# A change to a kernel

A Trainium2 kernel in raw Bass. Each change is traced through the code before it is run; then its result is given, and at the end why.

## The kernel

This version passes the check below. Parts that the changes do not touch are left out, as marked.

~~~python
from contextlib import ExitStack, contextmanager
import concourse.bass as bass
import concourse.mybir as mybir
F32 = mybir.dt.float32
BF16 = mybir.dt.bfloat16
I32 = mybir.dt.int32
U8 = mybir.dt.uint8
FP8 = mybir.dt.float8e4
ALU = mybir.AluOpType
ACT = mybir.ActivationFunctionType
AX = mybir.AxisListType.X
P = 128
N = 12500
E = 412500
# ... lines 15 to 35 left out
QUAD = 4
# ... lines 37 to 50 left out
HE = 1024
TL = HE // P
HS = -(-E // HE)
SUB = HE // 2
SUBS = 2 * HS
# ... lines 56 to 60 left out
RB = 8
W5, SC = 5 * C + 2, 2 * C + 2
# ... lines 63 to 67 left out
PARTS = GC // GB
# ... lines 69 to 77 left out
DONE = (HS - RB - (HS - RB) % RB - DONE_LAG * RB) // RB
DONE_PEEL = RB + (HS - RB) % RB + DONE_LAG * RB
HG = JG // 2
BLK2 = BLK + SLOTS + 8
J0 = 2 * DONE
JL = J - J0
assert 0 < DONE < PAIRS - 1 and JL > 1 and HS - RB > DONE_PEEL
CLEARS = 101
LONE_AT = (HS - 1) % RB
LONE_FIRST = LONE_AT + RB
LONES = (HS - LONE_FIRST + RB - 1) // RB
LONE_QUEUES = 8
PEEL = DONE_PEEL + 2 * RB
ACT_FROM, ACT_TURNS, ACT_AHEAD = DONE_PEEL + RB, 14, 19
# ... lines 92 to 98 stand in the diff
Z = T * C // CLEARS
class Chunk:
    def __init__(self, r, place, ring=NB, twice=0):
        self.r, self.place, self.ring, self.twice = r, place, ring, twice
        self.c = r * ring + place
        self.b, self.b2 = place % ring, place % 2
        self.turn = r + place // ring
        self.turn2 = r * (ring // 2) + place // 2
        self.turn4 = r * (ring // 4) + place // 4
        self.fifth = r * (ring // 5) + place // 5
    def before(self):
        return Chunk(self.r, self.place - 1, self.ring)
    def back(self, k):
        return Chunk(self.r, self.place - k, self.ring, self.twice)
def chunks(eng, body, total=CH, ring=NB, more=0):
    peel = ring + (total - ring) % ring + more * ring
    for c in range(peel):
        body(Chunk(0, c, ring))
    with eng.Fori(0, (total - peel) // ring) as r:
        for j in range(ring):
            body(Chunk(r, peel + j, ring))
def double_turns(eng, body, total, peel):
    assert (total - peel) % (2 * RB) == 0
    for c in range(peel):
        body(Chunk(0, c, RB))
    with eng.Fori(0, (total - peel) // (2 * RB)) as r:
        for j in range(2 * RB):
            body(Chunk(2 * r, peel + j, RB, r))
def early(h, n):
    return isinstance(h.c, int) and h.c < n
# ... lines 129 to 137 left out
class Chain:
    def __init__(self, eng, sem):
        self.eng, self.sem, self.base, self.n = eng, sem, 0, 0
    def link(self, ins):
        self.n += 1
        ins.then_inc(self.sem, 1)
        self.eng.wait_ge(self.sem, self.base + self.n)
    def at(self, base):
        self.base, self.n = base, 0
def build_program(nc, x, src, dst, nvec, fWh, fbh, fWo, fbo, flw, flb, aWh, abh, aWo, abo, alw, alb, out):
    scratch = lambda name, shape, dt=F32: nc.dram_tensor(name, shape, dt).ap()
# ... lines 149 to 154 left out
    T4 = scratch("table", (NP, ROW))
# ... lines 156 to 158 left out
    A = scratch("adjacency", (DP * P, WROW), U8)
    DST = scratch("dst_padded", (EP + BLK2,))
    SRC2 = scratch("src_split", (EP, 2), BF16)
    T5 = scratch("node_table", (NP, W5))
# ... lines 163 to 165 left out
    BASE = scratch("bases", (RR * ER // SUB,), I32)
    BASE_F = scratch("bases_f", (RR * ER // SUB,))
    ACC = scratch("node_sums", (NP, SC))
    LONE = scratch("lone_rows_at", (LONES + ACT_LONES, P), I32)
    top = ExitStack()
    with top:
        sb = lambda name, shape, dt=F32: top.enter_context(nc.sbuf_tensor(name, shape, dt))
        ident = sb("ident", [P, P])
        eps_col = sb("eps_col", [P, 1])
        end_idx = sb("end_idx", [P, J], I32)
        start_idx = sb("start_idx", [P, J], I32)
# ... lines 177 to 179 left out
        beyond = sb("beyond", [P, 1], I32)
        ones = sb("ones", [P, P])
        held = ExitStack()
        src_at = held.enter_context(nc.sbuf_tensor("src_at", [P, 2 * HQ, GC], I32))
        near_at = held.enter_context(nc.sbuf_tensor("near_at", [P, HQ, 2 * GC], BF16))
        slot_at = held.enter_context(nc.sbuf_tensor("slot_at", [P, J], I32))
        picked = held.enter_context(nc.sbuf_tensor("picked", [P, PICKS, 2, SLOTS, 2], BF16))
        with ExitStack() as ctx:
# ... lines 188 to 192 left out
            wide_src, dst_f = work_buf[:, 0:NEAR + T].bitcast(I32), nv_buf[:, 0:T]
# ... lines 194 to 199 left out
        with nc.If(general == 0):
            nc.all_engine_barrier()
            with semaphores(nc) as ahead_sem, nc.sbuf_tensor("edge_et", [P, RB, 4, TL], F32) as et:
                et_in = [ahead_sem(f"edge_et_in{b}") for b in range(2)]
                with ExitStack() as ctx:
                    x_parts = [ctx.enter_context(nc.sbuf_tensor(f"x_parts{i}", [P, J, 3 * C], BF16)) for i in range(2)]
                    values = ctx.enter_context(nc.sbuf_tensor("values", [P, 2 * J, DUO], BF16))
                    win = ctx.enter_context(nc.sbuf_tensor("win", [P, 2, 2, J, P], U8))
# ... lines 208 to 211 left out
                edge_pass(nc, src, LONE, T5, X1, Y3, ET, et, et_in, NEAR16, BASE, BASE_F, ACC, ident, eps_col, aWh, abh, aWo, abo, cnt, alw, alb, out)
            nc.all_engine_barrier()
        held.close()
        with nc.Else():
            nc.all_engine_barrier()
            with ExitStack() as ctx:
                sb = lambda name, shape, dt=F32: ctx.enter_context(nc.sbuf_tensor(name, shape, dt))
                src_sb = sb("src_sb", [P, T], I32)
                keep = sb("keep", [P, T])
                first_dst = sb("first_dst", [P, 1], I32)
                lead_idx = sb("lead_idx", [P, 1], I32)
# ... lines 223 to 228 left out
                for layer, table in ((1, x), (2, X), (3, X)):
                    gcn_pass(nc, f"l{layer}", table, src_sb, keep, S, run_end)
# ... lines 231 to 242 left out
def prepare(nc, src, dst, DST, wide_src, dst_f, src_in, dst_written, ident, eps_col, ones, node_ramp, rises, row_key):
    with semaphores(nc) as sem_, ExitStack() as ctx:
        sem = lambda name: sem_(f"prep_{name}")
        sb = lambda name, shape, dt=F32: ctx.enter_context(nc.sbuf_tensor(f"prep_{name}", shape, dt))
        dst_i = sb("dst_i", [P, T], I32)
# ... lines 248 to 255 left out
        def bring_in(eng, own, e, signal, padded, count):
            rows = e[0:(P - 1) * T].rearrange("(p t) -> p t", p=P - 1)
            eng.dma_start(own[0:96, :], rows[0:96, :]).then_inc(signal, 16)
            eng.wait_ge(padded, count)
            eng.dma_start(own[96:P - 1, :], rows[96:P - 1, :]).then_inc(signal, 16)
            eng.dma_start(own[P - 1:P, 0:E_LAST], e[(P - 1) * T:E].rearrange("(p t) -> p t", p=1)).then_inc(signal, 16)
# ... lines 262 to 318 left out
        sb = lambda name, shape, dt=F32: ctx.enter_context(nc.sbuf_tensor(f"all_{name}", shape, dt))
# ... lines 320 to 385 left out
def find_nodes(nc, x, src, dst, nvec, XP, DST, SRC2, ET, NEAR16, BASE, BASE_F, work_buf, nv_buf, wide_src, src_in, dst_written,
               src_f, node_ramp, rises, row_key, ident, ones, cnt, has, rcnt, end_idx, start_idx, beyond, src_at, near_at, slot_at, picked):
    with semaphores(nc) as sem_, ExitStack() as ctx:
        sem = lambda name: sem_(f"find_{name}")
        sb = lambda name, shape, dt=F32: ctx.enter_context(nc.sbuf_tensor(f"find_{name}", shape, dt))
# ... lines 391 to 409 left out
        base, base_i, after, gap = sb("base", [RR, 8]), sb("base_i", [RR, 8], I32), sb("after", [RR, 2], I32), sb("gap", [RR, 8])
# ... lines 411 to 437 left out
        lanes_ready, placed = sem("lanes_ready"), sem("placed")
# ... lines 439 to 480 left out
        def _(pe):
# ... lines 482 to 490 left out
            for k in range(NG):
# ... lines 492 to 496 left out
                mm.then_inc(placed, 1)
# ... lines 498 to 517 left out
        def _(act):
            def load(k):
# ... lines 520 to 523 left out
                for to, e in ((e_dst[:, b, :], dst), (e_src[:, b, :], src)):
                    rows = e[0:(RR - 1) * ER].rearrange("(r t) -> r t", t=ER)
                    act.dma_start(to[0:96, :], rows[0:96, cols]).then_inc(e_in[b], 16)
                    act.dma_start(to[96:RR - 1, :], rows[96:RR - 1, cols]).then_inc(e_in[b], 16)
# ... lines 528 to 542 left out
            for k in range(4):
# ... lines 544 to 546 left out
                for g in range(8):
# ... lines 548 to 550 left out
                    to = work[:, b, :, f * TL + 4 * u:f * TL + 4 * u + 4]
                    if f == 0:
                        to = to.bitcast(I32)
                    act.activation(to, edge_ps[turn % 2][:, :, :].rearrange("p t r -> p r t"), ACT.Copy).then_inc(e_taken, 1)
# ... lines 555 to 568 left out
        def _(sp):
# ... lines 570 to 593 left out
            for t in range(2 * HQ):
                at_edge = sp.value_load(first_at[0:1, t:t + 1], min_val=0, max_val=E - SPAN)
                for to, e in ((src_at, src), (span_dst.rearrange("p (t c) -> p t c", c=GC), dst)):
                    sp.dma_start(to[:, t, :], e[bass.ds(at_edge, SPAN)].rearrange("(p c) -> p c", c=GC)).then_inc(spans_in, 16)
        @block.vector
        def _(dve):
# ... lines 600 to 692 left out
            for g in range(NG):
# ... lines 694 to 700 left out
                dve.wait_ge(placed, g + 1)
# ... lines 702 to 754 left out
def gather_rows(pool, XP, src_at, rows, used, fetched, before, ahead=None):
    ring = len(fetched)
    for b in range(BLKS):
# ... lines 758 to 760 left out
        if before + b >= ring:
            pool.wait_ge(used, before + b - ring + 1)
        for e in range(2 * GB):
            i, at = (m * 2 * GB + e) // GC, (m * 2 * GB + e) % GC
            pool.indirect_dma_start(rows[:, b % ring, e, :], None, XP.rearrange("p (j c) -> (p j) c", c=3 * C),
                                    bass.IndirectOffsetOnAxis(ap=src_at[:, 2 * k + i, at:at + 1], axis=0))\
                .then_inc(fetched[b % ring], 16)
def first_layer(nc, SRC2, A, XP, XP2, parts, rcnt, cnt, ident, src_at, near_at, slot_at, picked, values, win):
    now, new = parts
    with semaphores(nc) as sem_, ExitStack() as ctx:
        sem = lambda name: sem_(f"one_{name}")
        sb = lambda name, shape, dt=F32: ctx.enter_context(nc.sbuf_tensor(f"one_{name}", shape, dt))
# ... lines 773 to 780 left out
        rows = sb("rows", [P, 2, 2 * GB, 3 * C], BF16)
        sel = sb("sel", [P, 2, GB, P, 2], BF16)
        count = [ctx.enter_context(nc.psum_tensor(f"one_count{s}", [P, 2, 512], F32)) for s in range(2)]
# ... lines 784 to 788 left out
        listed, hot_ready, counted, taken, issued, storing = (
            sem(n) for n in ("listed", "hot_ready", "counted", "taken", "issued", "storing"))
# ... lines 791 to 813 left out
        def _(sp):
            def store(h):
                sp.wait_ge(taken, (h.c + 1) * QUADS)
                sp.sem_inc(storing, 1)
                sp.dma_start(A[bass.ds(h.c * P, P), :],
                             win[:, h.b, :, :, :].rearrange("p h j n -> p (h j n)")).then_inc(stored[h.b], 16)
            def table(h):
                sp.wait_ge(made, h.c + 1)
                sp.sem_inc(storing, 1)
                sp.dma_start(XP2[:, bass.ds((h.c + HQ) * 6 * C, 6 * C)],
                             new[:, bass.ds((h.c + HQ) * 2, 2), :].rearrange("p j c -> p (j c)")).then_inc(tabled, 16)
            def step(h):
                if not early(h, 2):
                    store(h.back(2))
                if not early(h, 3):
                    table(h.back(3))
# ... lines 830 to 840 left out
        def _(dve):
# ... lines 842 to 866 left out
            def trim(h):
                om.at(h.c)
                own = picked[:, h.place % PICKS, :, :, 0]
                if not early(h, PICKED):
                    dve.wait_ge(slots_in[h.place % PICKS], 32 * (h.fifth + (h.place % PICKS >= PICKED)))
# ... lines 872 to 874 left out
            def step(h, more=True):
                dve.wait_ge(slots_ready, h.c + 1)
                for k in range(BLOCKS):
                    if k == 1 and more:
                        trim(h.back(-1))
                    if not early(h, 1) or k >= HOTS:
                        dve.wait_ge(counted, h.c * QUADS + (k - HOTS + 1) * (NBK // QUAD))
                    ns = slice(k * NBK, (k + 1) * NBK)
                    ids = lambda i, n: slot[:, h.b2, i, ns].rearrange("p (g n) -> p g n", n=DUO).unsqueeze(2)\
                        .broadcast_to([P, NBK // DUO, n, DUO])
                    ramp = lambda lo, n: values[:, lo:lo + n, :].unsqueeze(1).broadcast_to([P, NBK // DUO, n, DUO])
                    dve.tensor_tensor(low[:, k % HOTS, :, :, :], ramp(1, P), ids(0, P), ALU.is_equal)
                    dve.tensor_tensor(high[:, k % HOTS, :, :, :], ramp(0, 2 * J), ids(1, 2 * J), ALU.is_equal)\
                        .then_inc(hot_ready, 1)
                    if k == 4 and not early(h, 2):
                        finish(h.back(2))
                    if k == 2 and not early(h, 1):
                        pick(dve, h.back(1), sel, values, near_at, used, sel_ready, 0)
                    if k == 6 and h.place % PARTS == 0 and not early(h, 1):
                        edge_finish(h)
# ... lines 895 to 900 left out
        def _(pe):
# ... lines 902 to 914 left out
            def step(h, more=True):
                for s in range(QUADS):
# ... lines 917 to 922 left out
                    for i in range(QUAD):
                        k, g = s // (NBK // QUAD) % HOTS, s % (NBK // QUAD)
                        to = count[s % 2][:, i // 2, (i % 2) * 2 * J:(i % 2 + 1) * 2 * J]
# ... lines 926 to 952 left out
        def _(act):
# ... lines 954 to 963 left out
            def step(h, more=True):
                if not early(h, 2):
                    act.wait_ge(stored[h.b], 16 * h.turn)
                    act.wait_ge(summed, h.c - 1)
                for s in range(QUADS):
                    act.wait_ge(counted, h.c * QUADS + s + 1)
                    act.sem_inc(issued, 1)
                    to = win[:, h.b, :, :, s * QUAD:(s + 1) * QUAD].bitcast(FP8).rearrange("p h j (b n) -> p (h j) b n", b=2)
                    act.activation(to, count[s % 2][:, :, 0:4 * J].rearrange("p b (n v) -> p v b n", n=2),
                                   ACT.Copy, saturate=True).then_inc(taken, 1)
                    if s == 5 and more:
                        list_slots(h.back(-1))
# ... lines 976 to 985 left out
def edge_sums(pe, b, sel, rows, edge_acc, sel_ready, fetched, edge_made, used, layer):
    m, ring = b.place % PARTS, len(fetched)
    pe.wait_ge(fetched[b.place % ring], 16 * 2 * GB * (layer * BLKS // ring + (b.turn2 if ring == 2 else b.fifth) + 1))
# ... lines 989 to 1002 left out
class Item:
    def __init__(self, h, edge):
        assert h.ring == 2 * PARTS
        place = h.place + h.place // PARTS - edge
        self.n = h.r * (2 * PARTS + 2) + place
        self.slot, self.b2 = place % RN, place % 2
        self.turn = h.r * ((2 * PARTS + 2) // RN) + place // RN
# ... lines 1010 to 1019 left out
def later_layers(nc, A, XP2, XP3, parts, rcnt, src_at, near_at, values, win, x, T5, X1, Y3, eps_col, ident,
                 fWh, fbh, fWo, fbo, flw, flb, aWh, alw, alb, ET, et, et_in):
    with semaphores(nc) as sem_, ExitStack() as ctx:
        sem = lambda name: sem_(f"two_{name}")
        sb = lambda name, shape, dt=F32: ctx.enter_context(nc.sbuf_tensor(f"two_{name}", shape, dt))
        xw, rest = sb("xw", [P, 2, C]), sb("rest", [P, 2, C])
        xp = sb("xp", [P, 2, 3, C], BF16)
        rows = sb("rows", [P, PARTS, 2 * GB, 3 * C], BF16)
# ... lines 1028 to 1045 left out
        flux_ps = [ctx.enter_context(nc.psum_tensor(f"two_flux{i}", [P, 2, 2 * P], F32))[:, 0, :].rearrange("p (j c) -> p j c", j=2)
# ... lines 1047 to 1050 left out
        issued, summed, order, made, storing = (sem(n) for n in ("issued", "summed", "order", "made", "storing"))
# ... lines 1052 to 1055 left out
        sems = {k: sem(k) for k in names.split()}
# ... lines 1057 to 1078 left out
            def step(h):
                act.wait_ge(made, h.c + 1)
                act.sem_inc(issued, 1)
                pair = pair_of(h, 0) + HQ
                act.dma_start(XP3[:, bass.ds(pair * 6 * C, 6 * C)],
                              parts[0][:, bass.ds(pair * 2, 2), :].rearrange("p j c -> p (j c)")).then_inc(tabled, 16)
                if early(h, 3) and not early(h, 2):
                    set_up()
# ... lines 1087 to 1117 left out
        def _(sp):
# ... lines 1119 to 1124 left out
            def bring_x(it):
                if from_item(it, RN):
                    sp.wait_ge(sems["normed"], it.n - RN + 1)
                    sp.sem_inc(storing, 1)
# ... lines 1129 to 1134 left out
            def store(it):
                sp.wait_ge(sems["y3_done"], it.n + 1)
                sp.sem_inc(storing, 1)
# ... lines 1138 to 1142 left out
                sp.sem_inc(storing, 1)
# ... lines 1144 to 1146 left out
            def step(h):
                load(h, 1)
                for it in items(h):
                    bring_x(it)
                if not early(h, 4):
                    for it in items(h.back(4)):
                        store(it)
# ... lines 1154 to 1162 left out
        def _(pe):
# ... lines 1164 to 1177 left out
            def last(it):
                if from_item(it, 2):
                    pe.wait_ge(sems["o_used"], it.n - 1)
                to = flux_ps[it.b2].rearrange("p j c -> p (j c)")
# ... lines 1182 to 1184 left out
                pe.matmul(to, hT[2][:, :], WO[:, :, :].rearrange("p h c -> p (h c)"), start=False, stop=True).then_inc(sems["o_ready"], 1)
            stages = (turn, first, lambda it: hidden(it, 1), lambda it: hidden(it, 2), last)
            def step(h, layer, ending=False):
                b, now = (h.b2 + layer) % 2, parts[1 - layer]
                if layer or not early(h, 2):
                    pe.wait_ge(brought[b], 16 * (layer * ((DP + 1 - b) // 2) + h.turn2))
                if not early(h, 2):
                    pe.wait_ge(made, layer * DP + h.c - 1)
                elif layer:
                    pe.wait_ge(made, layer * DP)
                    pe.wait_ge(edge_made, layer * HQ)
                pe.sem_inc(issued, 1)
                due = items(h.back(1)) if layer and not early(h, 1) else []
                begins = (120, 20)
                if ending and h.c == DP - 1:
                    due, begins = items(h.back(1)) + items(h)[:1], (92, 12)
                for at in range(2 * J):
                    half, j = at // J, at % J
                    if at == J and not early(h, 1) and not (ending and h.c == DP - 1):
                        edge_sums(pe, h.back(1), sel, rows, edge_acc, sel_ready, fetched, edge_made, used, layer)
                    for it, begin in zip(due[::-1], begins):
                        if at >= begin and (at - begin) % 18 == 0 and (at - begin) // 18 < len(stages):
                            stages[(at - begin) // 18](it)
                            pe.sem_inc(issued, 1)
                    mm = pe.matmul(acc[b][:, half * 3 * C:(half + 1) * 3 * C], win[:, b, half, j, :].bitcast(FP8),
                                   now[:, j, :], start=(j == 0), stop=(j == J - 1))
                mm.then_inc(summed, 1)
                if ending and h.c == DP - 2:
                    edge_sums(pe, h, sel, rows, edge_acc, sel_ready, fetched, edge_made, used, layer)
# ... lines 1214 to 1221 left out
        def _(dve):
# ... lines 1223 to 1239 left out
            def step(h):
                if not early(h, 1):
                    pick(dve, h.back(1), sel, ramp, near_at, used, sel_ready, 0)
                    if h.place % PARTS == 0:
                        k = h.fifth - 1
                        oe.at(k * 8)
                        dve.wait_ge(used, h.c)
                        mean(oe, edge_pairs, 2 * k, edge_made)
                o.at(h.c * 8)
                dve.wait_ge(summed, h.c + 1)
                mean(o, pairs_of(acc[h.b2]), 2 * pair_of(h, 0) + 2 * HQ, made)
# ... lines 1251 to 1309 left out
            def norm(it, sums, done, final=False):
# ... lines 1311 to 1318 left out
                dve.wait_ge(x_in[it.slot], 16 * (it.turn + (2 if isinstance(it.n, int) and it.n == PAIRS - 1 else 1)))
# ... lines 1320 to 1369 left out
def gcn_pass(nc, tag, table, src_sb, keep, S, run_end):
    with semaphores(nc) as sem_, ExitStack() as ctx:
        sem = lambda name: sem_(f"{tag}_{name}")
        sb = lambda name, shape, dt=F32: ctx.enter_context(nc.sbuf_tensor(f"{tag}_{name}", shape, dt))
        rows = sb("rows", [P, NB, K, C])
        idx = sb("idx", [P, NB, K], I32)
# ... lines 1376 to 1383 left out
        with nc.Block() as block:
# ... lines 1385 to 1390 left out
                def step(h):
                    if not (early(h, NB)):
                        sp.wait_ge(summed, h.c - (NB - 1))
                    sp.dma_start(idx[:, h.b, :], src_sb[:, bass.ds(h.c * K, K)]).then_inc(idx_ready[h.b], 16)
                    if not (early(h, 3)):
                        store(h.c - 3, (h.b + 1) % NB)
# ... lines 1397 to 1402 left out
            def _(pool):
                def step(h):
                    pool.wait_ge(idx_ready[h.b], 16 * (h.turn + 1))
                    if not (early(h, NB)):
                        pool.wait_ge(stored[h.b], 16 * h.turn)
                    pool.sem_inc(issued, 1)
                    for k in range(K):
                        pool.indirect_dma_start(rows[:, h.b, k, :], None, table,
                                                bass.IndirectOffsetOnAxis(ap=idx[:, h.b, k:k + 1], axis=0))\
                            .then_inc(gathered[h.b], 16)
# ... lines 1413 to 1417 left out
                def step(h):
                    o.at(h.c * (K + 1))
                    o.link(dve.tensor_copy(kc[:, h.b2, :], keep[:, bass.ds(h.c * K, K)]))
                    dve.wait_ge(gathered[h.b], 16 * K * (h.turn + 1))
                    if early(h, 1):
                        dve.wait_ge(carry_zero, 1)
                    else:
                        dve.wait_ge(summed, h.c)
                    for k in range(K):
                        prev = carry[:, :] if k == 0 else rows[:, h.b, k - 1, :]
                        o.link(dve.scalar_tensor_tensor(rows[:, h.b, k, :], prev, kc[:, h.b2, k:k + 1],
                                                        rows[:, h.b, k, :], ALU.mult, ALU.add))
                    dve.tensor_copy(carry[:, :], rows[:, h.b, K - 1, :]).then_inc(summed, 1)
# ... lines 1431 to 1436 left out
    sb = lambda name, shape, dt=F32: ctx.enter_context(nc.sbuf_tensor(f"{tag}_m_{name}", shape, dt))
# ... lines 1438 to 1465 left out
        pool.indirect_dma_start(S, bass.IndirectOffsetOnAxis(ap=lead_idx[:, 0:1], axis=0), carried[:, 0:width], None,
                                compute_op=ALU.add).then_inc(mended, 16)
# ... lines 1468 to 1472 left out
        sb = lambda name, shape, dt=F32: ctx.enter_context(nc.sbuf_tensor(f"{tag}_{name}", shape, dt))
# ... lines 1474 to 1515 left out
def end_turns():
    gained = 0
    for c in range(HS - RB, HS + 5):
        yield c, gained, False
        if c in (HS - RB, HS - RB + 2):
            gained += 1
            yield c, gained, True
def end_step(lag, least, c, gained, again):
    now = max(lag - gained, least)
    if c - now >= HS or again and now == max(lag - gained + 1, least):
        return None
# ... lines 1527 to 1532 stand in the diff
    ACT_BACK = 8
    with semaphores(nc) as sem_, ExitStack() as ctx:
        sem = lambda name: sem_(f"edge_{name}")
# ... lines 1536 to 1542 stand in the diff
        near = sb("near", [WK, RB, HE], BF16)
        yd = sb("yd", [WK, 4, 2, 3 * C], BF16)
        sel_t = sb("sel_t", [WK, 2, HE], BF16)
        sel = sb("sel", [P, RB, TL, NW])
        yc = sb("yc", [P, 2, TL, C])
        hT = [sb(f"h{i}", [P, 2, 4 * P]) for i in range(3)]
# ... lines 1549 to 1551 left out
        base_i = sb("base_i", [1, SUBS + 2], I32)
        base_f = sb("base_f", [P, SUBS + 2])
        gap = sb("gap", [P, SUBS])
        edge_of = sb("edge_of", [P, 2 * HS])
# ... lines 1556 to 1570 left out
        node_sums, own = sb("node_sums", [P, 2, SC]), sb("own", [P, 2, W5])
# ... lines 1572 to 1575 left out
        end_sums, end_own, end_x = sb("end_sums", [P, JL, SC]), sb("end_own", [P, JL, W5]), sb("end_x", [P, JL, C])
# ... lines 1577 to 1584 left out
        names = ("cleared loaded setup order_a order_b ramps issued y_made tp_made sel_made h0_made h1_made h2_made m1_made m2_made "
                 "zp_made zp_used sq_made ssq_made std_made order_v v_made n_kept n_made weighed scaled raw_made raw_out edge_set fold_made seg_out stored padded storing base_in "
                 "done_in done_used done_squares done_rooted done_made done_out order_c "
                 "end_rows_in end_sums_in end_squares end_rooted end_made end_out order_e")
        sems = {k: sem(k) for k in names.split()}
        ring = lambda name, n: [sem(f"{name}{b}") for b in range(n)]
        gathered = ring("gathered", RB)
        near_in, yd_in = ring("near_in", 2), ring("yd_in", 4)
        lone_src_in, lone_scaled, lone_listed, lone_at_in, lone_placed = (
# ... lines 1594 to 1601 stand in the diff
            return eng.value_load(base_i[0:1, bass.ds(s, 1)], min_val=0, max_val=N - 1)
        def several(engine, a, most, why):
            return nc.values_load_multi_w_load_instructions(a, engines=(engine,), min_val=0, max_val=most, skip_runtime_bounds_check_because=why)[1]
        def fetch_rows(eng, engine, mine, at, to, signals):
# ... lines 1606 to 1612 stand in the diff
            eng.wait_ge(sems["seg_out"], h.c + 1)
            eng.sem_inc(sems["storing"], 1)
            if u == 0 and early(h, 1):
                eng.wait_ge(sems["padded"], 16)
            else:
                eng.wait_ge(sems["stored"], (2 * h.c + u) * 16)
            eng.sem_inc(sems["storing"], 1)
            eng.dma_start(ACC[bass.ds(at, NW), :], seg[u * NW:(u + 1) * NW, h.b, :]).then_inc(sems["stored"], 16)
        @block.sync
        def _(sp):
            L = sems["loaded"]
            sp.dma_start(base_i[:, :], BASE.rearrange("(o s) -> o s", o=1)[:, 0:SUBS + 2]).then_inc(sems["base_in"], 16)
            first = src[LONE_FIRST * HE:(LONE_FIRST + (LONES - 1) * RB) * HE].rearrange("(k t) -> k t", t=RB * HE)[:, 0:P]
# ... lines 1626 to 1630 left out
            sp.dma_start(lone_src[LONES - 1:LONES, :], src[(HS - 1) * HE:(HS - 1) * HE + P].rearrange("(k t) -> k t", k=1)).then_inc(lone_src_in, 16)
# ... lines 1632 to 1644 left out
            sp.dma_start(LONE[0:LONES, :], lone_bytes[:, :]).then_inc(lone_listed, 16)
            sp.dma_start(LONE[LONES:LONES + ACT_LONES, :], act_bytes[:, :]).then_inc(lone_listed, 16)
            sp.wait_ge(sems["base_in"], 16)
            bases = []
            def out_of_pair(pair):
                sp.wait_ge(sems["done_made"], pair + 1)
                sp.sem_inc(sems["storing"], 1)
# ... lines 1652 to 1683 stand in the diff
                        sp.wait_ge(sems["v_made"], h.c - 4)
                        sp.sem_inc(sems["storing"], 1)
                        sp.wait_ge(sems["n_made"], h.c - 4)
                        sp.sem_inc(sems["storing"], 1)
                    if not early(h, 4):
                        sp.dma_start(et[:, h.b:h.b + 4, :, :].rearrange("p s f t -> p s (f t)"),
# ... lines 1690 to 1692 left out
                    bases[:] = several(mybir.EngineType.SP, base_i[0:1, bass.ds(2 * h.c, RB)], N - 1, "bases are held at or under the last node")
                at_turn = 2 * (h.place % 4)
                if h.place == PEEL and at_turn:
                    bases[at_turn:] = several(mybir.EngineType.SP, base_i[0:1, bass.ds(2 * h.c, RB - at_turn)], N - 1, "bases are held at or under the last node")
# ... lines 1697 to 1699 left out
                if not early(h, DONE_PEEL):
                    turn, pair = (h.place - DONE_PEEL) % RB, h.r + (h.place - DONE_PEEL) // RB
                    if turn == 0:
                        sp.wait_ge(sems["stored"], (h.c - BACK) * 2 * 16)
                        sp.sem_inc(sems["storing"], 1)
                        sp.wait_ge(sems["done_used"], pair + 1)
                        sp.sem_inc(sems["storing"], 1)
                        sp.dma_start(node_sums[:, :, :], ACC.rearrange("(j p) c -> p j c", p=P)[:, bass.ds(2 * pair, 2), :]).then_inc(sems["done_in"], 16)
                        sp.dma_start(own[:, :, :], T5.rearrange("(j p) c -> p j c", p=P)[:, bass.ds(2 * pair, 2), :]).then_inc(sems["done_in"], 16)
# ... lines 1709 to 1722 stand in the diff
            for c in range(HS - RB - ACT_BACK, HS):
                for u in range(2):
                    store(sp, Chunk(0, c, RB), u)
                if c == HS - 7:
                    out_of_pair(DONE - 1)
            sp.wait_ge(sems["stored"], 2 * HS * 16)
            sp.sem_inc(sems["storing"], 1)
            sp.dma_start(end_sums[:, :, :], tiles(ACC)).then_inc(sems["end_sums_in"], 16)
            sp.wait_ge(sems["end_made"], 1)
            sp.sem_inc(sems["storing"], 1)
# ... lines 1733 to 1735 left out
            sp.sem_inc(sems["storing"], 1)
            sp.wait_ge(sems["end_out"], 32)
        @block.gpsimd
        def _(pool):
# ... lines 1740 to 1743 left out
            def step(h):
                pool.wait_ge(et_in[h.b // 4], 16 * (h.turn + 1))
                if not early(h, RB):
                    pool.wait_ge(sems["raw_made"], h.c - RB + 1)
                pool.sem_inc(sems["issued"], 1)
# ... lines 1749 to 1755 stand in the diff
                        pool.sem_inc(sems["issued"], 1)
                    pool.indirect_dma_start(rows[:, h.b, t, :], None, T5,
                                            bass.IndirectOffsetOnAxis(ap=et[:, h.b, 0, t:t + 1].bitcast(I32), axis=0))\
                        .then_inc(gathered[h.b], 32 if (lone or apart) and t == TL - 1 else 16)
            double_turns(pool, step, HS, PEEL)
        @block.tensor
        def _(pe):
            pe.wait_ge(sems["setup"], 1)
            def turn(h):
# ... lines 1765 to 1769 left out
                for pr in range(4):
                    to = tp[:, pr * P:(pr + 1) * P]
                    pe.matmul(to, yc[:, h.b % 2, 2 * pr:2 * pr + 2, :].rearrange("p t c -> p (t c)"), ident[:, :], is_transpose=True, start=True, stop=False)
                    for e in range(2):
                        t = 2 * pr + e
                        mm = pe.matmul(to, yd[:, h.b % 4, pr // 2, (1 - e) * C:(3 - e) * C], sel_t[:, h.b % 2, t * P:(t + 1) * P],
# ... lines 1776 to 1783 left out
            def last(h):
# ... lines 1785 to 1787 left out
                to = zp[h.b % 2]
                pe.matmul(to[:, :, :].rearrange("p t c -> p (t c)"), ones[:, :], bo3[:, :, :].rearrange("p t c -> p (t c)"),
                          start=True, stop=False)
                for pr in range(4):
                    mm = pe.matmul(to[:, 2 * pr:2 * pr + 2, :].rearrange("p t c -> p (t c)"), hT[2][:, h.b % 2, pr * P:(pr + 1) * P],
# ... lines 1793 to 1816 left out
            def step(h):
                turn(h)
                for k, run in stages:
                    if not early(h, k):
                        run(h.back(k))
            stages = ((1, lambda h: layer(h, 1)), (2, lambda h: layer(h, 2)), (3, last), (5, sums), (6, join))
            chunks(pe, step, HS - RB, RB)
            for c, gained, again in end_turns():
                if c < HS and not again:
# ... lines 1826 to 1831 left out
        def _(act):
# ... lines 1833 to 1868 left out
            def list_rows(h):
                if h.place == ACT_FROM:
                    act.wait_ge(lone_listed, 32)
                    act.dma_start(act_at[:, :], LONE[bass.ds(LONES + h.twice, 1), :]).then_inc(act_at_in, 16)
            def fetch_own(h):
                turn = h.place - ACT_FROM - 1
                if turn < 0 or turn >= ACT_TURNS:
                    return
                if turn == 0:
                    act.wait_ge(act_at_in, 16 * (h.twice + 1))
                    act.sem_inc(sems["issued"], 1)
                    act.wait_ge(act_placed, 16 * (h.twice + 1))
                    act.sem_inc(sems["issued"], 1)
                fetch_rows(act, mybir.EngineType.Activation, range(ACT_FETCHED[turn], ACT_FETCHED[turn + 1]), act_at, act_rows, act_in)
            def step(h):
                ats = None
                if not early(h, ACT_BACK):
                    ats = several(mybir.EngineType.Activation, base_i[0:1, bass.ds(2 * h.back(ACT_BACK).c, 2)], N - 1, "bases are held at or under the last node")
                    store(act, h.back(ACT_BACK), 0, ats[0])
                take_y(h)
                for k, run in stages[:3]:
                    if not early(h, k):
                        run(h.back(k))
                if not early(h, ACT_BACK):
                    store(act, h.back(ACT_BACK), 1, ats[1])
                for k, run in stages[3:]:
                    if not early(h, k):
                        run(h.back(k))
                done_root(h)
                list_rows(h)
                fetch_own(h)
            def done_root(h):
                if not early(h, DONE_PEEL) and (h.place - DONE_PEEL) % RB == 4:
                    act.wait_ge(sems["done_squares"], h.r + (h.place - DONE_PEEL) // RB + 1)
# ... lines 1903 to 1905 left out
            double_turns(act, step, HS - RB, ACT_FROM)
            for c, gained, again in end_turns():
                if c < HS and not again:
# ... lines 1909 to 1918 left out
        def _(dve):
# ... lines 1920 to 1923 left out
            dve.sem_inc(act_placed, 16)
            dve.wait_ge(lone_src_in, 64)
            dve.tensor_scalar(act_bytes[:, :], act_src[:, :], float(4 * W5), None, ALU.mult).then_inc(lone_scaled, 1)
            dve.tensor_scalar(lone_bytes[:, :], lone_src[:, :], float(4 * W5), None, ALU.mult).then_inc(lone_scaled, 1)
# ... lines 1928 to 1976 left out
            def flux(h, behind=LAG):
# ... lines 1978 to 1980 left out
                to = rows[:, h.b, :, X_F0:X_F0 + C]
# ... lines 1982 to 1986 left out
                dve.tensor_tensor(to, to, n0, ALU.mult).then_inc(sems["order_v"], 1)
# ... lines 1988 to 1990 left out
                dve.tensor_tensor(to, to, part[:, :, :], ALU.add).then_inc(sems["v_made"], 1)
# ... lines 1992 to 2003 left out
            def scale(h):
# ... lines 2005 to 2014 left out
                to = rows[:, h.b, :, X_F0:X_F0 + C]
                dve.tensor_tensor(to, to, part[:, :, :], ALU.subtract).then_inc(sems["scaled"], 1)
# ... lines 2017 to 2052 left out
            def step(h):
                spread(h)
                if not early(h, 1):
                    flux(h.back(1))
                if not early(h, LAG):
                    squared(h.back(LAG))
                if not early(h, DONE_PEEL):
                    done(h, (h.place - DONE_PEEL) % RB)
                if not early(h, LAG):
                    scale(h.back(LAG))
# ... lines 2063 to 2104 left out
        sb = lambda name, shape, dt=F32: ctx.enter_context(nc.sbuf_tensor(f"mlp_{name}", shape, dt))
# ... lines 2106 to 2130 left out
        sems = {k: sem(k) for k in names.split()}
# ... lines 2132 to 2284 left out
def flux_pass(nc, T4, B, NV, S4, src_sb, keep, first_dst, run_end, ident, eps_col, aWh, abh, aWo, abo):
    Q = K // 2
    H = K * C // 512
    with semaphores(nc) as sem_, ExitStack() as ctx:
        sem = lambda name: sem_(f"flux_{name}")
        sb = lambda name, shape, dt=F32: ctx.enter_context(nc.sbuf_tensor(f"flux_{name}", shape, dt))
        ps = lambda name, shape: ctx.enter_context(nc.psum_tensor(f"flux_{name}", shape, F32))
        rows = sb("rows", [P, NB, K, ROW])
# ... lines 2293 to 2321 left out
        sems = {k: sem(k) for k in names.split()}
        ring = lambda name, n: [sem(f"{name}{b}") for b in range(n)]
# ... lines 2324 to 2346 left out
            def step(h):
                if not early(h, NB):
                    sp.wait_ge(sems["summed"], h.c - (NB - 1))
                sp.dma_start(idx[:, h.b, :], src_sb[:, bass.ds(h.c * K, K)]).then_inc(idx_ready[h.b], 16)
                sp.dma_start(nv[:, h.b, :, :].rearrange("p k c -> p (k c)"),
                             NVv[:, bass.ds(h.c * (2 * K), 2 * K)]).then_inc(nv_ready[h.b], 16)
                if not early(h, 2):
                    sp.wait_ge(sems["y_turned"], h.c - 1)
                sp.dma_start(yr[:, h.b2, :, :].rearrange("p k c -> p (k c)"),
                             Bv[:, bass.ds(h.c * (K * C), K * C)]).then_inc(yr_ready[h.b2], 16)
                if not early(h, 3):
                    store(h.c - 3, (h.b2 + 1) % 2)
# ... lines 2359 to 2367 left out
            def step(h):
                pool.wait_ge(idx_ready[h.b], 16 * (h.turn + 1))
                if not early(h, NB):
                    pool.wait_ge(sems["v_done"], h.c - (NB - 1))
                pool.sem_inc(sems["issued"], 1)
                for k in range(K):
                    pool.indirect_dma_start(rows[:, h.b, k, :], None, T4,
                                            bass.IndirectOffsetOnAxis(ap=idx[:, h.b, k:k + 1], axis=0))\
                        .then_inc(gathered[h.b], 16)
# ... lines 2377 to 2380 left out
            def step(h):
                pe.wait_ge(sems["h0_ready"], h.c + 1)
                if not early(h, 1):
                    pe.wait_ge(sems["h_ready"], h.c * 6 - 4)
                for q in range(Q):
                    mm = pe.transpose(tp[:, q * P:(q + 1) * P], h0[:, h.b2, 2 * q:2 * q + 2, :].rearrange("p k c -> p (k c)"),
                                      ident[:, :])
                    if q % 4 == 3:
                        mm.then_inc(sems["turned"], 1)
                for i, m in ((0, mp), (1, mp2)):
                    for half in range(H):
                        pe.wait_ge(sems["h_ready"], h.c * 6 + i * H + half + 1)
                        cols = slice(512 * half, 512 * half + 512)
                        pe.matmul(m[:, cols], W[:, i, :], hT[i][:, cols], start=True, stop=True).then_inc(sems["m_ready"], 1)
                if not early(h, 1):
                    pe.wait_ge(sems["z_used"], h.c)
                for half in range(H):
                    pe.wait_ge(sems["h_ready"], h.c * 6 + 2 * H + half + 1)
                    pe.matmul(zp[:, 512 * half:512 * half + 512], ones[0:1, :], bo8[0:1, :, :].rearrange("p j c -> p (j c)"),
                              start=True, stop=False)
                    for q in range(4):
                        cols = slice((4 * half + q) * P, (4 * half + q + 1) * P)
                        mm = pe.matmul(zp[:, cols], hT[2][:, cols], WO[:, :], start=False, stop=(q == 3))
                    mm.then_inc(sems["z_ready"], 1)
# ... lines 2405 to 2454 left out
            def step(h):
                turn_y(h)
                if not early(h, 1):
                    layers(h.before())
# ... lines 2459 to 2538 left out
            def step(h):
                spread(h)
                if not early(h, 1):
                    combine(h.before())
# ... lines 2543 to 2551 left out
        sb = lambda name, shape, dt=F32: ctx.enter_context(nc.sbuf_tensor(f"fin_{name}", shape, dt))
# ... lines 2553 to 2646 left out
~~~

## The check

Each version is built for the chip and then run in the instruction-level simulator with its race detector on. The run must end, and the outputs must be finite and agree with the reference within bounds. A version can fail by a data race, a semaphore race, a deadlock, NaN or inf, wrong values, a read of memory that it has not written, or a refusal by the build. The simulator fills memory that was never written with NaN and refuses most reads of bytes that still belong to an earlier tile.

## Change 1, to the kernel above

~~~diff
--- before.py
+++ after.py
@@ -86,13 +86,14 @@
 LONE_AT = (HS - 1) % RB
 LONE_FIRST = LONE_AT + RB
 LONES = (HS - LONE_FIRST + RB - 1) // RB
-LONE_QUEUES = 8
+LONE_QUEUES = 4
 PEEL = DONE_PEEL + 2 * RB
 ACT_FROM, ACT_TURNS, ACT_AHEAD = DONE_PEEL + RB, 14, 19
 ACT_TARGET = ACT_FROM + ACT_AHEAD
 ACT_LONES = (HS - RB - ACT_FROM) // (2 * RB)
 ACT_FETCHED = tuple(8 * k + 4 * max(0, k - 10) for k in range(ACT_TURNS + 1))
-LONE_FETCHED = (0, 20, 40, 60, 80, 96, 112, P)
+ROW_PARTS = 2
+LONE_TURN = P // RB
 assert ACT_FETCHED[-1] == P and PEEL <= ACT_TARGET < PEEL + 2 * RB and ACT_TARGET + 2 * RB * (ACT_LONES - 1) < HS
 assert ACT_TARGET % RB != LONE_AT and (HS - RB - ACT_FROM) % (2 * RB) == 0 and (HS - PEEL) % (2 * RB) == 0
 assert E - (HS - 1) * HE >= P and LONE_FIRST + (LONES - 1) * RB == HS - 1
@@ -1527,6 +1528,9 @@
     return ring_step(c - now)
 def ring_step(c):
     return Chunk((c - DONE_PEEL) // RB, DONE_PEEL + (c - DONE_PEEL) % RB, RB)
+def sp_end(c):
+    turns = (HS - 2 * RB - PEEL) // (2 * RB)
+    return Chunk(2 * turns, c - 2 * RB * turns, RB, turns)
 def edge_pass(nc, src, LONE, T5, X1, Y3, ET, et, et_in, NEAR16, BASE, BASE_F, ACC, ident, eps_col, aWh, abh, aWo, abo, cnt, alw, alb, out):
     LAG = 4
     BACK = STORE_LAG
@@ -1536,7 +1540,7 @@
         sb = lambda name, shape, dt=F32: ctx.enter_context(nc.sbuf_tensor(f"edge_{name}", shape, dt))
         ps = lambda name, shape: ctx.enter_context(nc.psum_tensor(f"edge_{name}", shape, F32))
         rows = sb("rows", [P, RB, TL, W5])
-        lone_rows, lone_at = sb("lone_rows", [P, W5]), sb("lone_at", [1, P], I32)
+        lone_rows, lone_at = sb("lone_rows", [P, 2, W5]), sb("lone_at", [1, 2, P], I32)
         act_rows, act_at = sb("act_rows", [P, W5]), sb("act_at", [1, P], I32)
         lone_src, lone_bytes = sb("lone_src", [LONES, P], I32), sb("lone_bytes", [LONES, P], I32)
         act_src, act_bytes = sb("act_src", [ACT_LONES, P], I32), sb("act_bytes", [ACT_LONES, P], I32)
@@ -1592,10 +1596,12 @@
         near_in, yd_in = ring("near_in", 2), ring("yd_in", 4)
         lone_src_in, lone_scaled, lone_listed, lone_at_in, lone_placed = (
             sem(n) for n in ("lone_src_in", "lone_scaled", "lone_listed", "lone_at_in", "lone_placed"))
-        lone_in, act_in = ring("lone_in", LONE_QUEUES), ring("act_in", LONE_QUEUES)
+        lone_in, act_in = [ring(f"lone_in{b}_", LONE_QUEUES) for b in range(2)], ring("act_in", LONE_QUEUES)
         act_at_in, act_placed = sem("act_at_in"), sem("act_placed")
-        lone_number = lambda h: h.r + (h.place - LONE_AT - 1) // RB
-        row_bytes = lambda a: a.bitcast(U8).rearrange("o (a c) -> o a c", a=2)
+        lone_number = lambda h: h.r + (h.place - LONE_AT) // RB
+        lone_side = lambda h: (h.place - LONE_AT) // RB % 2
+        lone_turn = lambda h: h.twice + (h.place - LONE_AT) // RB // 2
+        row_bytes = lambda a: a.bitcast(U8).rearrange("o (a c) -> o a c", a=ROW_PARTS)
         n_loaded = 16 * (2 * (2 + 3 + 1) + 4)
         block = ctx.enter_context(nc.Block())
         def base_of(eng, s):
@@ -1606,7 +1612,7 @@
             begins = several(engine, at[0:1, mine.start:mine.stop], (N - 1) * 4 * W5, "node numbers of the edges' sources")
             table = T5.rearrange("n c -> (n c)").bitcast(U8)
             for i, begin in zip(mine, begins):
-                eng.dma_start(row_bytes(to[i:i + 1, :]), table[bass.ds(begin, 4 * W5)].rearrange("(o a c) -> o a c", o=1, a=2))\
+                eng.dma_start(row_bytes(to[i:i + 1, :]), table[bass.ds(begin, 4 * W5)].rearrange("(o a c) -> o a c", o=1, a=ROW_PARTS))\
                     .then_inc(signals[i % LONE_QUEUES], 16)
         def store(eng, h, u, at=None):
             at = base_of(eng, 2 * h.c + u) if at is None else at
@@ -1652,32 +1658,32 @@
                 sp.dma_start(out[bass.ds(2 * P * pair, 2 * P), :].rearrange("(j p) c -> p j c", p=P), res[:, :, :]).then_inc(sems["done_out"], 16)
             def list_lone(h):
                 n = lone_number(h)
-                if early(h, LONE_AT + 2):
+                if early(h, LONE_AT + 1):
                     sp.wait_ge(lone_listed, 32)
                     sp.sem_inc(sems["storing"], 1)
-                sp.dma_start(lone_at[:, :], LONE[bass.ds(n, 1), :]).then_inc(lone_at_in, 16)
+                sp.dma_start(lone_at[:, lone_side(h), :], LONE[bass.ds(n, 1), :]).then_inc(lone_at_in, 16)
             def fetch_lone(h, turn):
-                n = lone_number(h)
                 if turn == 0:
-                    sp.wait_ge(lone_at_in, 16 * (n + 1))
+                    sp.wait_ge(lone_at_in, 16 * (lone_number(h) + 1))
                     sp.sem_inc(sems["storing"], 1)
-                    if not early(h, LONE_AT + 2):
-                        sp.wait_ge(lone_placed, 16 * n)
-                        sp.sem_inc(sems["storing"], 1)
-                fetch_rows(sp, mybir.EngineType.SP, range(LONE_FETCHED[turn], LONE_FETCHED[turn + 1]), lone_at, lone_rows, lone_in)
+                if turn == 0 and not early(h, LONE_AT + 2 * RB):
+                    sp.wait_ge(lone_placed, 16 * (lone_number(h) - 1))
+                    sp.sem_inc(sems["storing"], 1)
+                side = lone_side(h)
+                fetch_rows(sp, mybir.EngineType.SP, range(LONE_TURN * turn, LONE_TURN * (turn + 1)), lone_at[:, side, :], lone_rows[:, side, :], lone_in[side])
             def place_rows(h, n, arrived, fetched_rows, placed):
                 for q in range(LONE_QUEUES):
                     sp.wait_ge(arrived[q], 16 * P // LONE_QUEUES * (n + 1))
                     sp.sem_inc(sems["storing"], 1)
                 sp.wait_ge(sems["raw_made"], h.c - RB + 1)
                 sp.sem_inc(sems["storing"], 1)
-                sp.dma_start(rows[:, h.b, 0, :], fetched_rows[:, :]).then_inc(placed, 16)
+                sp.dma_start(rows[:, h.b, 0, :], fetched_rows).then_inc(placed, 16)
             def step(h):
-                turn_of_lone = (h.place - LONE_AT - 1) % RB
+                turn_of_lone = (h.place - LONE_AT) % RB
                 if not early(h, 4):
                     sp.wait_ge(sems["tp_made"], h.c - 3)
                     sp.sem_inc(sems["storing"], 1)
-                if turn_of_lone == 0 and not early(h, LONE_AT + 1):
+                if turn_of_lone == 0 and not early(h, LONE_AT) and not (isinstance(h.c, int) and h.c == HS - 1):
                     list_lone(h)
                 if h.place % 4 == 0:
                     if not early(h, RB):
@@ -1709,14 +1715,15 @@
                         sp.dma_start(x_own[:, :, :], X1.rearrange("(j p) c -> p j c", p=P)[:, bass.ds(2 * pair, 2), :]).then_inc(sems["done_in"], 16)
                     elif turn == 1 and not early(h, DONE_PEEL + RB):
                         out_of_pair(pair - 1)
-                if not early(h, LONE_AT + 1):
-                    if turn_of_lone < RB - 1:
-                        fetch_lone(h, turn_of_lone)
-                    else:
-                        place_rows(h, lone_number(h), lone_in, lone_rows, lone_placed)
+                if not early(h, LONE_AT) and not (isinstance(h.c, int) and h.c == HS - 1):
+                    fetch_lone(h, turn_of_lone)
+                if turn_of_lone == 0 and not early(h, LONE_FIRST):
+                    place_rows(h, lone_turn(h.back(RB)), lone_in[1 - lone_side(h)], lone_rows[:, 1 - lone_side(h), :], lone_placed)
                 if h.place == ACT_TARGET:
-                    place_rows(h, h.twice, act_in, act_rows, act_placed)
-            double_turns(sp, step, HS, PEEL)
+                    place_rows(h, h.twice, act_in, act_rows[:, :], act_placed)
+            double_turns(sp, step, HS - 2 * RB, PEEL)
+            for c in range(HS - 2 * RB, HS):
+                step(sp_end(c))
             tiles = lambda a: a.rearrange("(j p) c -> p j c", p=P)[:, J0:J, :]
             sp.dma_start(end_own[:, :, :], tiles(T5)).then_inc(sems["end_rows_in"], 16)
             sp.dma_start(end_x[:, :, :], tiles(X1)).then_inc(sems["end_rows_in"], 16)
@@ -1749,7 +1756,7 @@
                 lone, apart = h.place % RB == LONE_AT and not early(h, LONE_FIRST), h.place == ACT_TARGET
                 for t in range(1 if lone or apart else 0, TL):
                     if lone and t == TL - 1:
-                        pool.wait_ge(lone_placed, 16 * (lone_number(h) + 1))
+                        pool.wait_ge(lone_placed, 16 * lone_number(h))
                         pool.sem_inc(sems["issued"], 1)
                     if apart and t == TL - 1:
                         pool.wait_ge(act_placed, 16 * (h.twice + 2))
~~~

### Trace

**Step 1. The diff in order.**
- Constants: `LONE_QUEUES` goes 8 to 4, `LONE_FETCHED` goes, and `ROW_PARTS = 2` and `LONE_TURN = P // RB` = 16 come.
- `sp_end(c)`: builds chunks for an unrolled tail of the SP program.
- Buffers: `lone_rows` becomes [P, 2, W5] and `lone_at` [1, 2, P].
- Semaphores: `lone_in` becomes two sides of 4, and `act_in` 4.
- `lone_number` drops its `- 1`; `lone_side` and `lone_turn` are new.
- `fetch_rows`: `a=ROW_PARTS`.
- `list_lone`, `fetch_lone`, `place_rows`: sided, with moved steps and a `lone_placed` wait of one number less.
- SP `step`: lists and fetches from `LONE_AT`, in eight turns, and places one ring later.
- SP driver: the loop ends at `HS - 2 * RB`, then 16 unrolled steps.
- Pool: waits `16 * lone_number(h)`.

**Step 2. Numbers.** HS = ceil(412500/1024) = 403, LONE_AT = 402 % 8 = 2, LONE_FIRST = 10, LONES = 50. With L = DONE_LAG, DONE_PEEL = 11 + 8L, PEEL = 27 + 8L, ACT_TARGET = 38 + 8L. The assert `(HS - PEEL) % (2 * RB) == 0` makes L odd. The new loop covers 387 - PEEL = 360 - 8L steps, also a multiple of 16, so the assert in `double_turns` holds.

**Step 3. Does `sp_end` reproduce what the last loop trip gave?** turns = (360 - 8L)/16. For c = 387, place = 387 - (360 - 8L) = PEEL; for c = 402, place = PEEL + 15. The fields are r = 2·turns and twice = turns, and `self.c = r * ring + place` = c. These are the values of trip number `turns` of the old loop. `h.place == PEEL` renews `bases[at_turn:]` again at 387. `pair = h.r + (h.place - DONE_PEEL) // RB` gives 48 - L = DONE - 1 at c = 395, and `out_of_pair(DONE - 1)` still comes afterwards. `ACT_TARGET` is met at c = 398 with `h.twice` = turns. That makes turns + 1 = (376 - 8L)/16 = ACT_LONES placements in all. Chunk indices are now Python integers, as in the peel, and the printed `early` bounds are far below 387.

**Step 4. Are all 50 lists fetched?** `list_lone` runs where `(place - 2) % 8 == 0`, from c = 2 to 394. `lone_number` is 0 at c = 2, 1 at 10, 49 at 394. In the loop it is 2r + (place - 2)//8, which equals (c - 2)//8. Row n of LONE serves chunk 10 + 8n. The row turns run c = 2 + 8n to 9 + 8n, rows 16·turn to 16·turn + 15, so 8 × 16 = 128 rows. Number 49 uses c = 394..401, all in the unrolled tail, and c = 402 is barred by `h.c == HS - 1` as an int. No read of a LONE row 50 as a lone list occurs.

**Step 5. Side parity.** `lone_side` uses only `place`. Is the parity stable when r moves? h.r is 2r, so number and (place - 2)//8 have equal parity. `lone_turn` = twice + ((place - 2)//8)//2 is then number//2. At c = 402, `h.back(RB)` keeps `twice`, giving 49//2 = 24; side(h) is that of 50, so 0, and `1 - 0` picks side 1, where number 49 was fetched.

**Step 6. First placements.** c = 10: list 1 into side 1, wait `lone_at_in` 32, fetch its first 16 rows. Then `place_rows(h, 0, lone_in[0], lone_rows[:, 0, :])` waits each of 4 semaphores for `16 * P // 4 * 1` = 512. Rows with i % 4 == q number 32, and 32 × 16 = 512. The target is `rows[:, 2, 0, :]` after `raw_made` ≥ 3, so chunk 2 is finished. A middle one, c = 202: it places number 24 with n = 12 and a wait of 512·13; side 0 has then had numbers 0, 2, …, 24, thirteen sets. The last one waits 512·25 = 12800, the same height the eight-way version reached (256·50).

**Step 7. Reuse of `lone_rows[:, side]`.** Number 2 begins at c = 18, where `not early(h, 18)` holds, and waits `lone_placed` ≥ 16·(2 - 1) = 16. That is the completion of placement 0, the last reader of side 0. Number 1 at c = 10 skips the wait but uses untouched side 1. In general number n waits 16(n - 1), meaning placements 0..n-2 have landed, and n - 2 is the reader of its side. The placement of n - 1 stands later in the same step, so the wait does not need something behind itself.

**Step 8. Can increments of two sets mix?** Set n + 2 on a side starts at c = 18 + 8n, after SP itself passed the 512-multiple wait at c = 10 + 8n. Between those steps only the other side's semaphores rise.

**Step 9. Does `lone_placed` carry two DMAs in flight?** At c = 10 + 8n the fetch of n + 1 waits 16n, then placement n is issued. At c = 402 that fetch is absent, and so is its wait for 16·49. Placement 49 is nevertheless held by `raw_made` ≥ 395, which needs chunk 394. Pool waited `16 * lone_number` = 16·49 before the last gather of chunk 394. Placement 48 is therefore complete, and a count of 16·50 can only mean all fifty.

**Step 10. Pool.** At chunk 10 + 8n `lone_number` is n + 1, so the wait is 16(n + 1), the value the old expression gave. Bytes t = 0 come from the placement; the `gathered` total keeps its 32 on the last gather.

**Step 11. `lone_at`.** `list_lone` at c = 2 waits `lone_listed` 32, since c < 3. List n overwrites the side last read by SP's own loads at c = 2 + 8(n - 2) + 7, before it in program order. The wait `lone_at_in` 16(n + 1) follows each list directly, so one list DMA is outstanding at a time. Every partition and element of both sides is written before it is read: 128 rows of full W5.

**Step 12. Act path.** `act_in` now has 4 semaphores, filled through `signals[i % LONE_QUEUES]`: 512 per set, and `place_rows` waits 512(twice + 1). The next set waits `act_placed`, whose initial 16 comes from the vector program. Both sides of the count use the same constant.

**Step 13. Shapes and space.** `lone_rows[:, side, :]` is [128, W5]; a one-row slice cast to bytes splits by 2 as before, since 4·W5 is even. Side 1 starts on a 4-byte boundary. `lone_at[:, side, :]` is [1, 128], matching the LONE row. The DMAs touch SBUF and DRAM only. Growth is W5·4 + 512 bytes, under 2 KiB for C = 64; the total cannot be formed because several shapes are left out. Semaphores fall by four.

**Step 14. Weighing.** Nothing printed yields a missing write, a double use or an unsatisfiable wait. The riskiest new access is the fetch into a side of `lone_rows` while the other side is still to be placed. It is closed by `sp.wait_ge(lone_placed, 16 * (lone_number(h) - 1))`. The end case without that wait is closed by the `raw_made` wait in `place_rows`. The residual risk is space, or a use of a changed name in a part left out. The forecast is a pass.

Verdict before the run: it passes the check (chance of passing: 88 in 100).

### Result

The version passed the check. It also gave the right result on a Trainium2 chip.

## Why change 1 passed

A near version failed with a semaphore race:

~~~text
SemaphoreRace: SP (I-36564) waits for semaphore $170 edge_lone_in0 >= 256, which can be met by SP (I-35984) (incremented it to 16), SP (I-35992) (incremented it to 32), SP (I-36047) (incremented it to 48), SP (I-36055) (incremented it to 64), SP (I-36131) (incremented it to 80), SP (I-36139) (incremented it to 96), SP (I-36196) (incremented it to 112), SP (I-36204) (incremented it to 128), SP (I-36261) (incremented it to 144), SP (I-36269) (incremented it to 160), SP (I-36326) (incremented it to 176), SP (I-36334) (incremented it to 192), SP (I-36414) (incremented it to 208), SP (I-36422) (incremented it to 224), SP (I-36479) (incremented it to 240), SP (I-36487) (incremented it to 256) and  [cut]
~~~

From that version to this one:

~~~diff
--- before.py
+++ after.py
@@ -87,5 +87,5 @@
 LONE_FIRST = LONE_AT + RB
 LONES = (HS - LONE_FIRST + RB - 1) // RB
-LONE_QUEUES = 8
+LONE_QUEUES = 4
 PEEL = DONE_PEEL + 2 * RB
 ACT_FROM, ACT_TURNS, ACT_AHEAD = DONE_PEEL + RB, 14, 19
@@ -1597,8 +1597,9 @@
         lone_src_in, lone_scaled, lone_listed, lone_at_in, lone_placed = (
             sem(n) for n in ("lone_src_in", "lone_scaled", "lone_listed", "lone_at_in", "lone_placed"))
-        lone_in, act_in = ring("lone_in", LONE_QUEUES), ring("act_in", LONE_QUEUES)
+        lone_in, act_in = [ring(f"lone_in{b}_", LONE_QUEUES) for b in range(2)], ring("act_in", LONE_QUEUES)
         act_at_in, act_placed = sem("act_at_in"), sem("act_placed")
         lone_number = lambda h: h.r + (h.place - LONE_AT) // RB
         lone_side = lambda h: (h.place - LONE_AT) // RB % 2
+        lone_turn = lambda h: h.twice + (h.place - LONE_AT) // RB // 2
         row_bytes = lambda a: a.bitcast(U8).rearrange("o (a c) -> o a c", a=ROW_PARTS)
         n_loaded = 16 * (2 * (2 + 3 + 1) + 4)
@@ -1670,5 +1671,5 @@
                     sp.sem_inc(sems["storing"], 1)
                 side = lone_side(h)
-                fetch_rows(sp, mybir.EngineType.SP, range(LONE_TURN * turn, LONE_TURN * (turn + 1)), lone_at[:, side, :], lone_rows[:, side, :], lone_in)
+                fetch_rows(sp, mybir.EngineType.SP, range(LONE_TURN * turn, LONE_TURN * (turn + 1)), lone_at[:, side, :], lone_rows[:, side, :], lone_in[side])
             def place_rows(h, n, arrived, fetched_rows, placed):
                 for q in range(LONE_QUEUES):
@@ -1718,5 +1719,5 @@
                     fetch_lone(h, turn_of_lone)
                 if turn_of_lone == 0 and not early(h, LONE_FIRST):
-                    place_rows(h, lone_number(h) - 1, lone_in, lone_rows[:, 1 - lone_side(h), :], lone_placed)
+                    place_rows(h, lone_turn(h.back(RB)), lone_in[1 - lone_side(h)], lone_rows[:, 1 - lone_side(h), :], lone_placed)
                 if h.place == ACT_TARGET:
                     place_rows(h, h.twice, act_in, act_rows[:, :], act_placed)
~~~

The risky place is the step at c = 10 + 8n. There `fetch_lone(h, turn_of_lone)` issues the first 16 rows of set n + 1, and only then does `place_rows` wait for set n.

Near version: both sets signalled one ring, `lone_in`, of eight semaphores. Set 0 gives each semaphore 128/8 = 16 increments of 16, which is 256. The message lists 16 such increments, "incremented it to 16" up to "256", then "and" before the cut. The cut part is likely set 1's rows 0 and 8, already issued at c = 10. The wait for 256 could then be met while a row of set 0 was still in flight.

This version: `lone_in[side]` in the fetch and `lone_in[1 - lone_side(h)]` in the placement keep neighbouring sets on separate semaphores. `lone_turn(h.back(RB))` counts only sets of that side, so set 0 needs 32 × 16 = 512 on each of four. Set n + 2 returns to the side at c = 18 + 8n, after SP has passed the wait at c = 10 + 8n.

The rule comes from the message and agrees with the Trainium skill on DMA: two DMAs in flight that share a semaphore can fill each other's count.

The trace in hindsight. The deciding step was 8, with the counts of 5 and 6. They recount correctly: 49//2 = 24, 512·13 for number 24, 512·25 = 12800.

Step 1 is false if "places one ring later" means a moved placement. It stands at c = 10 + 8n before and after; the listing and the first fetch turn moved, from c = 3 + 8n to 2 + 8n, and the fetch now takes eight turns instead of seven.

Step 9 takes `raw_made` ≥ 395 to follow chunk 394's gathers; the lines that raise it are left out. Step 13 guesses "for C = 64" and forms no space total. The pass settles the space doubt, and any unprinted use of the changed names, for this build. The chip run gave the right result but is no proof of ordering.

To carry over. When a prefetch of the next buffer is moved ahead of the wait for the current one, check that the two sets' DMAs signal different semaphores, unless the next set's increments are ordered after the ones that the wait counts, and that each wait counts only the sets sent to its own semaphore.
